# Transformer layer with causal multi-head attention and an eight-expert gated feed-forward

A Trainium2 kernel in raw Bass, and a series of changes to it. Each change is traced through the code, then its result is given.

The kernel runs three phases in turn, `project`, `attend` and `feed`, and each gives every engine its own instruction stream ordered by explicit semaphores. `project` normalises tiles of 512 rows, multiplies them by the query, key and value weights, and stores queries and keys as high and low parts in scratch DRAM. `attend` walks 16 groups of four heads: the PE interleaves 40 score units with 141 small items, from 137 of which the vector engine reduces row maxima, ACT takes exponentials, GpSimd masks the diagonal blocks, and the PE multiplies by the values and a column block of ones that yields the denominators. SP moves maxima, numerators, denominators and reciprocals through DRAM, while query, key and value stacks are double-buffered by group parity and `ps_m` has three banks. `feed` divides by the denominators, projects, routes and adds the eight experts, tile by tile.

## The inputs

The reference program's inputs, by name, type and shape:

~~~text
L0_attn_x: float32 [4, 2048, 256]
L0_attn_wq: float32 [256, 256]
L0_attn_bq: float32 [256]
L0_attn_wk: float32 [256, 256]
L0_attn_bk: float32 [256]
L0_attn_wv: float32 [256, 256]
L0_attn_bv: float32 [256]
L0_attn_wo: float32 [256, 256]
L0_attn_bo: float32 [256]
L0_ffn_Wg: float32 [8, 256, 256]
L0_ffn_Wu: float32 [8, 256, 256]
L0_ffn_Wd: float32 [8, 256, 256]
L0_ffn_Wr: float32 [256, 8]
L0_ffn_temperature: float32 [1]
~~~

## The kernel

This version passes the check below. Parts that the changes do not touch are left out, as marked.

~~~python
import math
from contextlib import ExitStack
import concourse.bass as bass
from concourse import mybir
F32 = mybir.dt.float32
F32R = mybir.dt.float32r
BF16 = mybir.dt.bfloat16
ALU = mybir.AluOpType
ACT = mybir.ActivationFunctionType
AX_X = mybir.AxisListType.X
P = 128
B, S, D = 4, 2048, 256
H, HD = 16, 16
E, I = 8, 256
KT = D // P
TILE = 512
BLOCKS = TILE // P
TILES_B = S // TILE
TILES = B * TILES_B
G = 4
GROUPS_B = H // G
GROUPS = B * GROUPS_B
VW = 2 * HD
EPS = 1e-5
LOW = -3.0e38
def wait_apart(engine, sem, value, passed):
    engine.wait_ge(sem, value)
    engine.sem_inc(passed, 1)
class Tally:
    def __init__(self, sem, per_tile):
        self.sem, self.per_tile, self.count = sem, per_tile, 0
    def start(self):
        self.count = 0
    def up(self, instruction):
        instruction.then_inc(self.sem, 1)
        self.count += 1
    def wait(self, engine, tile):
        engine.wait_ge(self.sem, tile * self.per_tile + self.count)
    def end(self):
        assert self.count == self.per_tile, (self.count, self.per_tile)
# ... lines 41 to 66 left out
LN_CHAIN = 4 + 4 + 5
def project(nc, ident, x_in, wq, bq, wk, bk, wv, bv, q_hi, q_lo, k_hi, k_lo, v_all):
    with ExitStack() as ctx:
        def sb(name, shape, dt=F32):
            return ctx.enter_context(nc.sbuf_tensor("pr_" + name, shape, dt))
        def sem(name):
            return ctx.enter_context(nc.semaphore("pr_" + name))
# ... lines 74 to 86 left out
        ps_T = [ctx.enter_context(nc.psum_tensor(f"pr_psT{m}", [P, TILE], F32)) for m in range(KT)]
        ps_qk = [ctx.enter_context(nc.psum_tensor(f"pr_psqk{m}", [P, TILE], F32)) for m in range(4)]
        ps_v = [ctx.enter_context(nc.psum_tensor(f"pr_psv{m}", [P, 2, D], F32)) for m in range(2)]
# ... lines 90 to 104 left out
        STORES = 4 + BLOCKS
        block = ctx.enter_context(nc.Block())
        @block.sync
        def _(sp):
            for n, w in enumerate((wq, wk, wv)):
                sp.dma_start(w_sb[:, n], w.rearrange("(k p) n -> p k n", p=P)).then_inc(consts, 16)
            for n, bias in enumerate((bq, bk)):
                sp.dma_start(bias_col[:, n], bias.rearrange("(k p) -> p k", p=P),
                             allow_slow_non_contiguous=True).then_inc(consts, 16)
            for n in range(2):
                sp.dma_start(bv_row[:, n], bv.rearrange("(a n) -> a n", a=1).to_broadcast([P, D])).then_inc(consts, 16)
            for k in range(2):
                sp.sem_inc(stored[k], 16 * STORES)
                sp.dma_start(x_t[k][:], x_in[k * TILE:(k + 1) * TILE, :].rearrange(
                    "(j p) d -> p j d", p=P)).then_inc(x_landed[k], 16)
            def store(b, t, j, k):
                sp.wait_ge(lo_ready, t * 4 + 4)
                sp.wait_ge(v_ready, t * 2 + 4)
                rows, cols = bass.ds(b * D, D), bass.ds(j * (2 * TILE) + k * TILE, TILE)
                for dram, tile, m in ((q_hi, qk_h, 0), (q_lo, qk_l, 0), (k_hi, qk_h, 2), (k_lo, qk_l, 2)):
                    sp.dma_start(dram[rows, cols].rearrange("(m p) n -> p m n", p=P),
                                 tile[k][:, m:m + 2].bitcast(F32)).then_inc(stored[k], 16)
                for i in range(BLOCKS):
                    sp.dma_start(
                        v_all[bass.ds(b * GROUPS_B, GROUPS_B),
                              bass.ds(j * (2 * TILE) + (k * TILE + i * P), P), :].rearrange("g p n -> p g n"),
                        v_t[k][:, i].rearrange("p (g h) n -> p g (h n)", h=G)).then_inc(stored[k], 16)
            def pair(b, j, load):
                for k in range(2):
                    t = b * TILES_B + j * 2 + k
                    if load:
                        sp.wait_ge(xn_ready, t * BLOCKS + BLOCKS)
                        sp.dma_start(x_t[k][:], x_in[bass.ds(b * S + j * (2 * TILE) + (k + 2) * TILE, TILE), :].rearrange(
                            "(j p) d -> p j d", p=P)).then_inc(x_landed[k], 16)
                    store(b, t, j, k)
            with sp.Fori(0, B - 1) as b:
                with sp.Fori(0, TILES_B // 2) as j:
                    pair(b, j, True)
            for j in range(TILES_B // 2):
                pair(B - 1, j, j < TILES_B // 2 - 1)
            for k in range(2):
                sp.wait_ge(stored[k], 16 * STORES * (TILES // 2 + 1))
        @block.gpsimd
        def _(pool):
            for k in range(2):
                pool.memset(v_t[k][:], 1.0).then_inc(ones, 1)
            with pool.Fori(0, B) as b:
                with pool.Fori(0, TILES_B // 2) as j:
                    for k in range(2):
                        t = b * TILES_B + j * 2 + k
                        n = b * (TILES_B // 2) + j
                        pool.wait_ge(stored[k], n * (16 * STORES) + 16 * STORES)
                        for m in range(4):
                            pool.wait_ge(hi_ready, t * 4 + m + 1)
                            pool.tensor_tensor(qk_l[k][:, m], qk_f[k][:, m], qk_h[k][:, m].bitcast(F32),
                                               ALU.subtract).then_inc(lo_ready, 1)
        @block.scalar
        def _(act):
            def root(t):
                act.wait_ge(var_ready, t + 1)
                act.activation(small[:, 1, :], small[:, 0, :], ACT.Sqrt).then_inc(std_ready, 1)
            def transposed(t, k):
                for m in range(KT):
                    act.wait_ge(xT_psum, t * KT + m + 1)
                    act.activation(xnT[k][:, m], ps_T[m][:], ACT.Identity).then_inc(xT_ready, 1)
            def with_bias(t, k, nth, after):
                act.wait_ge(stored[k], nth * (16 * STORES) + 16 * STORES)
                for m in range(4):
                    act.wait_ge(qk_psum, t * 4 + m + 1)
                    act.activation(qk_f[k][:, m], ps_qk[m][:], ACT.Identity,
                                   bias=bias_col[:, m // 2, m % 2:m % 2 + 1]).then_inc(qk_full, 1)
                    if m == 1 and after:
                        root(t + 1)
                if after:
                    transposed(t + 1, 1 - k)
            act.sem_inc(qk_full, 4)
            act.wait_ge(consts, 16 * 7)
            root(0)
            transposed(0, 0)
            with act.Fori(0, TILES // 2 - 1) as it:
                for k in range(2):
                    with_bias(it * 2 + k, k, it, True)
            for k in range(2):
                with_bias(TILES - 2 + k, k, TILES // 2 - 1, k == 0)
        @block.vector
        def _(dve):
            chain = Tally(chain_sem, LN_CHAIN)
            def normalise(t, k, nth):
                dve.wait_ge(x_landed[k], nth * 16 + 16)
                chain.start()
                ln_variance(dve, chain, t, passed, x_t[k], stats, moments, small, var_ready)
                ln_root(dve, chain, t, small, var_ready, std_ready)
                chain.end()
                ln_scale(dve, x_t[k], moments, small, xn[k], xn_ready)
            def tile(t, k, nth, after):
                if after:
                    normalise(t + 1, 1 - k, nth + k)
                dve.wait_ge(stored[k], nth * (16 * STORES) + 16 * STORES)
                for m in range(4):
                    dve.wait_ge(qk_full, t * 4 + m + 5)
                    dve.tensor_copy(qk_h[k][:, m], qk_f[k][:, m]).then_inc(hi_ready, 1)
                for m in range(2):
                    dve.wait_ge(v_psum, t * 2 + m + 1)
                    dve.tensor_tensor(
                        v_t[k][:, 2 * m:2 * m + 2, :, 0:HD].rearrange("p j h c -> p (j h) c"),
                        ps_v[m][:].rearrange("p j (h c) -> p (j h) c", c=HD),
                        bv_row[:].rearrange("p j (h c) -> p (j h) c", c=HD), ALU.add).then_inc(v_ready, 1)
            dve.sem_inc(v_ready, 2)
            dve.wait_ge(consts, 16 * 7)
            dve.wait_ge(ones, 2)
            normalise(0, 0, 0)
            with dve.Fori(0, TILES // 2 - 1) as it:
                for k in range(2):
                    tile(it * 2 + k, k, it, True)
            for k in range(2):
                tile(TILES - 2 + k, k, TILES // 2 - 1, k == 0)
        @block.tensor
        def _(pe):
            def transpose(t, k):
                pe.wait_ge(xn_ready, t * BLOCKS + BLOCKS)
                for m in range(KT):
                    for j in range(BLOCKS):
                        ins = pe.transpose(ps_T[m][:, j * P:(j + 1) * P], xn[k][:, j, m * P:(m + 1) * P], ident[:])
                    ins.then_inc(xT_psum, 1)
            def tile(t, k, after):
                pe.wait_ge(xT_ready, t * KT + KT)
                for m in range(4):
                    pe.wait_ge(qk_full, t * 4 + m + 1)
                    for c in range(KT):
                        ins = pe.matmul(ps_qk[m][:], w_sb[:, m // 2, c, (m % 2) * P:(m % 2 + 1) * P],
                                        xnT[k][:, c], start=(c == 0), stop=(c == KT - 1))
                    ins.then_inc(qk_psum, 1)
                if after:
                    transpose(t + 1, 1 - k)
                for m in range(2):
                    pe.wait_ge(v_ready, t * 2 + m + 1)
                    for j in range(2):
                        for c in range(KT):
                            ins = pe.matmul(ps_v[m][:, j], xnT[k][:, c, (2 * m + j) * P:(2 * m + j + 1) * P],
                                            w_sb[:, 2, c], start=(c == 0), stop=(c == KT - 1))
                    ins.then_inc(v_psum, 1)
            pe.wait_ge(consts, 16 * 7)
            transpose(0, 0)
            with pe.Fori(0, TILES // 2 - 1) as it:
                for k in range(2):
                    tile(it * 2 + k, k, True)
            tile(TILES - 2, 0, True)
            tile(TILES - 1, 1, False)
UNITS = [(j, kb, max(0, kb - BLOCKS * j) * P) for j in reversed(range(TILES_B)) for kb in range(BLOCKS * (j + 1))]
LAST = {max(u for u, x in enumerate(UNITS) if x[0] == j): j for j in range(TILES_B)}
NU = len(UNITS)
AHEAD = 2
RING = 4
QB = S // P
LATER = 4
EXTRA = 16
BANKS = 3
KMAX = P - 2
KSCORE = P
def max_items():
    items = []
    for j in reversed(range(TILES_B)):
        for h in range(0, G, 2):
            for head in (h, h + 1):
                items.append(("chunk", j, j, [(head, 3, 0, 4 * P)]))
                items.append(("chunk", j, j, [(head, 2, 0, 3 * P), (head, 0, 3 * P, P)]))
            pair = [(h, 1, 0, 2 * P), (h + 1, 1, 2 * P, 2 * P)]
            items += [("chunk", j, j, [x]) for x in pair] if (j, h) == (0, 0) else [("chunk", j, j, pair)]
        for c in reversed(range(j)):
            items += [("chunk", j, c, [(h, i, 0, TILE)]) for i in range(BLOCKS) for h in range(G)]
    for j in range(TILES_B):
        last = max(y for y, x in enumerate(items) if x[0] == "chunk" and x[1] == j)
        items.insert(min(last + 1 + LATER, len(items)), ("rows", j))
    return items
ITEMS = max_items()
NI = len(ITEMS)
EARLY = ITEMS.index(("rows", TILES_B - 1)) + 1 + EXTRA
LAST_CHUNK = {max(y for y, x in enumerate(ITEMS) if x[0] == "chunk" and x[1] == j): j for j in range(TILES_B)}
assert NI % BANKS == 0
RECIPROCALS = 20
def item_plan():
    items = [(0, y) for y in range(EARLY, NI)] + [(1, y) for y in range(EARLY)]
    def vector_time(y):
        return 900 if ITEMS[y][0] == "rows" else TILE + 120
    pieces = [w for u in UNITS for w in (2 * (TILE - u[2]), 2 * (TILE - u[2]), 4 * (TILE - u[2]))]
    whole, plan, at, done, spent = sum(vector_time(y) for _, y in items), [], 0, 0, 0
    for w in pieces:
        at += w
        piece = []
        while done < len(items) and spent <= whole * at / sum(pieces):
            piece.append(items[done])
            spent += vector_time(items[done][1])
            done += 1
        plan.append(piece)
    return plan
def sums(dram, n):
    return dram[bass.ds(n * G, G), :].rearrange("h (a n) -> (h a) n", n=G * S // P)
def attend(nc, ident, q_hi, q_lo, k_hi, k_lo, v_all, m_all, num_all, den_all, rec_all):
    with ExitStack() as ctx:
        def sb(name, shape, dt=F32):
            return ctx.enter_context(nc.sbuf_tensor("at_" + name, shape, dt))
        def sem(name):
            return ctx.enter_context(nc.semaphore("at_" + name))
        q_st = [sb(f"q{k}", [KSCORE, G, S], F32R) for k in range(2)]
        k_st = [sb(f"k{k}", [KSCORE, G, S], F32R) for k in range(2)]
        v_st = [sb(f"v{k}", [P, QB, G * VW]) for k in range(2)]
        probs = [sb(f"probs{r}", [P, G, TILE]) for r in range(RING)]
        mask = sb("mask", [P, P], BF16)
        ident16 = sb("ident16", [P, P], BF16)
        part = sb("part", [P, TILES_B, G, BLOCKS, TILES_B])
        row_max = sb("row_max", [P, G, BLOCKS])
        max_h = sb("max_h", [P, G * BLOCKS], F32R)
        neg_max = sb("neg_max", [P, TILES_B, 2, G * BLOCKS])
        max_rows = sb("max_rows", [P, P], F32R)
        o_sb = [sb(f"o{k}", [P, TILE]) for k in range(2)]
        den = sb("den", [P, G * S // P])
        ps_s = [ctx.enter_context(nc.psum_tensor(f"at_pss{m}", [P, 2, TILE], F32)) for m in range(2)]
        ps_m = [ctx.enter_context(nc.psum_tensor(f"at_psm{m}", [P, TILE], F32)) for m in range(BANKS)]
        ps_o = ctx.enter_context(nc.psum_tensor("at_pso", [P, TILE], F32))
        mask_zero = sem("mask_zero")
        passed_dve, passed_pool, passed_sp = sem("passed_dve"), sem("passed_pool"), sem("passed_sp")
        init = sem("init")
        landed = [[sem(f"landed{k}{c}") for c in range(TILES_B)] for k in range(2)]
        v_landed = [sem(f"v_landed{k}") for k in range(2)]
        item_psum = sem("item_psum")
        item_done = sem("item_done")
        max_step = sem("max_step")
        rows_saved = sem("rows_saved")
        rows_landed = [sem(f"rows_landed{j}") for j in range(TILES_B)]
        score_psum = sem("score_psum")
        exp_ready = sem("exp_ready")
        masked = sem("masked")
        unit_done = sem("unit_done")
        o_ready = sem("o_ready")
        o_stored = [sem(f"o_stored{k}") for k in range(2)]
        den_landed = sem("den_landed")
        rec_ready, rec_saved = sem("rec_ready"), sem("rec_saved")
        block = ctx.enter_context(nc.Block())
        QUARTER = 8 * 16
        MAX_STEPS = 4
        STORED = 2 * G * 16
        def load_quarter(sp, n, k, c):
            cols = slice(c * TILE, (c + 1) * TILE)
            rows = bass.ds(n * (G * HD), G * HD)
            for stack, halves in ((q_st[k], (q_hi, q_hi, q_lo, q_lo)), (k_st[k], (k_hi, k_lo, k_hi, k_lo))):
                for slot, dram in enumerate(halves):
                    sp.dma_start(stack[slot * HD:(slot + 1) * HD, :, cols].bitcast(F32),
                                 dram[rows, cols].rearrange("(h r) n -> r h n", r=HD)).then_inc(landed[k][c], 16)
        def load_v(sp, n, k):
            for c in range(TILES_B):
                sp.dma_start(v_st[k][:, c * BLOCKS:(c + 1) * BLOCKS],
                             v_all[bass.ds(n, 1), c * TILE:(c + 1) * TILE, :].rearrange(
                                 "a (i p) n -> p (a i) n", p=P)).then_inc(v_landed[k], 16)
        @block.sync
        def _(sp):
            def store_maxima(n, k, j):
                nth = n * TILES_B + (TILES_B - 1 - j)
                done = n * NI + (ITEMS.index(("rows", j)) + 1)
                wait_apart(sp, item_done, done, passed_sp)
                rows = bass.ds(n * P + j * (P // TILES_B), P // TILES_B)
                sp.dma_start(m_all[rows, :], max_rows[j * (P // TILES_B):(j + 1) * (P // TILES_B)].bitcast(F32)).then_inc(rows_saved, 16)
                wait_apart(sp, rows_saved, nth * 16 + 16 * (TILES_B + 1), passed_sp)
                sp.dma_start(q_st[k][KMAX:KSCORE, :, j * TILE:(j + 1) * TILE].bitcast(F32),
                             m_all[rows, :].rearrange("(a h i) n -> a h (i n)", a=2, h=G)).then_inc(rows_landed[j], 16)
            def next_quarter(n, k, c):
                last = max(u for u, x in enumerate(UNITS) if x[0] == c)
                wait_apart(sp, score_psum, n * (2 * NU) + 2 * (last + 1), passed_sp)
                load_quarter(sp, n + 2, k, c)
            def store_output(n, j):
                wait_apart(sp, o_ready, n * TILES_B + (TILES_B - j + 1), passed_sp)
                for h in range(G):
                    sp.dma_start(num_all[bass.ds(n * (G * HD) + h * HD, HD), j * TILE:(j + 1) * TILE],
                                 o_sb[j % 2][h * VW:h * VW + HD]).then_inc(o_stored[j % 2], 16)
                    sp.dma_start(den_all[bass.ds(n * G + h, 1), j * TILE:(j + 1) * TILE],
                                 o_sb[j % 2][h * VW + HD:h * VW + HD + 1]).then_inc(o_stored[j % 2], 16)
            def load_sums(n):
                for m in range(2):
                    wait_apart(sp, o_stored[m], n * (2 * STORED) + 3 * STORED, passed_sp)
                if not isinstance(n, int) or n > 0:
                    wait_apart(sp, rec_saved, n * 16, passed_sp)
                sp.dma_start(den[:], sums(den_all, n)).then_inc(den_landed, 16)
            def store_reciprocals(n):
                wait_apart(sp, rec_ready, n + 1, passed_sp)
                sp.dma_start(sums(rec_all, n), den[:]).then_inc(rec_saved, 16)
            def group(n, k, load=True, after=True, very_first=False):
                store_maxima(n, k, 2)
                if load:
                    next_quarter(n, k, 3)
                store_output(n, 3)
                if not very_first:
                    load_sums(n - 1)
                store_maxima(n, k, 1)
                store_maxima(n, k, 0)
                if load:
                    next_quarter(n, k, 2)
                store_output(n, 2)
                if not very_first:
                    store_reciprocals(n - 1)
                if load:
                    next_quarter(n, k, 1)
                if after:
                    store_maxima(n + 1, 1 - k, 3)
                store_output(n, 1)
                if load:
                    next_quarter(n, k, 0)
                store_output(n, 0)
                if load:
                    load_v(sp, n + 2, k)
            sp.wait_ge(init, 8)
            for n in range(2):
                for c in reversed(range(TILES_B)):
                    load_quarter(sp, n, n, c)
                load_v(sp, n, n)
            store_maxima(0, 0, 3)
            group(0, 0, very_first=True)
            group(1, 1)
            with sp.Fori(1, GROUPS // 2 - 1) as it:
                for k in range(2):
                    group(it * 2 + k, k)
            group(GROUPS - 2, 0, load=False)
            group(GROUPS - 1, 1, load=False, after=False)
            sp.wait_ge(rec_saved, 16 * (GROUPS - 1))
            for k in range(2):
                sp.wait_ge(o_stored[k], STORED * (2 * GROUPS + 1))
        @block.gpsimd
        def _(pool):
            pool.memset(mask[:], 0.0).then_inc(mask_zero, 1)
            pool.wait_ge(mask_zero, 1)
            pool.affine_select(out=mask[:], in_=mask[:], compare_op=ALU.is_ge, fill=LOW,
                               base=0, pattern=[[-1, P]], channel_multiplier=1).then_inc(init, 1)
            with pool.Fori(0, GROUPS) as n:
                for u, (j, kb, first) in enumerate(UNITS):
                    if kb < BLOCKS * j:
                        continue
                    wait_apart(pool, exp_ready, n * (2 * NU) + 2 * (u + 1), passed_pool)
                    diagonal = probs[u % RING][:, :, first:first + P]
                    pool.affine_select(out=diagonal, in_=diagonal, compare_op=ALU.is_ge, fill=0.0, base=0,
                                       pattern=[[0, G], [1, P]], channel_multiplier=-1).then_inc(masked, 1)
        @block.scalar
        def _(act):
            def exponentials(n, u):
                _, _, first = UNITS[u]
                for half in range(2):
                    act.wait_ge(score_psum, n * (2 * NU) + 2 * u + half + 1)
                    act.activation(probs[u % RING][:, 2 * half:2 * half + 2, first:], ps_s[half][:, :, first:],
                                   ACT.Exp, scale=HD ** -0.5).then_inc(exp_ready, 1)
            def group(n, after=True):
                for u in range(NU):
                    if u + AHEAD < NU:
                        exponentials(n, u + AHEAD)
                    elif after:
                        exponentials(n + 1, u + AHEAD - NU)
                    if u in LAST:
                        j = LAST[u]
                        act.wait_ge(unit_done, n * NU + u + 1)
                        act.wait_ge(o_stored[j % 2], n * (2 * STORED) + STORED * ((TILES_B - 1 - j) // 2 + 1))
                        act.activation(o_sb[j % 2][:], ps_o[:], ACT.Copy).then_inc(o_ready, 1)
            act.sem_inc(o_ready, 1)
            for k in range(2):
                act.sem_inc(o_stored[k], STORED)
            for u in range(AHEAD):
                exponentials(0, u)
            with act.Fori(0, GROUPS - 1) as n:
                group(n)
            group(GROUPS - 1, after=False)
        @block.vector
        def _(dve):
            dve.sem_inc(rows_saved, 16 * TILES_B)
            dve.memset(neg_max[:], 0.0).then_inc(init, 1)
            dve.memset(part[:], LOW).then_inc(init, 1)
            dve.tensor_copy(ident16[:], ident[:]).then_inc(init, 1)
            for k in range(2):
                dve.memset(q_st[k][4 * HD:, :, :].bitcast(F32), 0.0).then_inc(init, 1)
                dve.memset(k_st[k][4 * HD:, :, :].bitcast(F32), 1.0).then_inc(init, 1)
            dve.wait_ge(init, 8)
            def turn_over(n):
                dve.wait_ge(den_landed, n * 16 + 16)
                dve.reciprocal(den[:], den[:]).then_inc(rec_ready, 1)
            def group(n, reciprocals=True):
                for y, item in enumerate(ITEMS):
                    if y == RECIPROCALS and reciprocals:
                        turn_over(n - 2)
                    if item[0] == "rows":
                        j = item[1]
                        rows = slice(j * (P // TILES_B), (j + 1) * (P // TILES_B))
                        dve.wait_ge(rows_saved, n * (16 * TILES_B) + 16 * (TILES_B - j))
                        dve.wait_ge(item_psum, n * NI + y + 1)
                        dve.tensor_copy(max_rows[rows], ps_m[y % BANKS][rows, 0:P]).then_inc(item_done, 1)
                        continue
                    _, j, c, segments = item
                    dve.wait_ge(item_psum, n * NI + y + 1)
                    _, i, first, width = segments[0]
                    if width == segments[-1][3]:
                        h = segments[0][0]
                        dve.tensor_reduce(part[:, j, h:h + len(segments), i, c], ps_m[y % BANKS][:, first:first + len(segments) * width].rearrange(
                            "p (a n) -> p a n", n=width), AX_X, ALU.max).then_inc(item_done, 1)
                    else:
                        for h, i, first, width in segments:
                            ins = dve.tensor_reduce(part[:, j, h, i, c:c + 1], ps_m[y % BANKS][:, first:first + width], AX_X, ALU.max)
                        ins.then_inc(item_done, 1)
                    if y not in LAST_CHUNK:
                        continue
                    steps = n * (TILES_B * MAX_STEPS) + (TILES_B - 1 - j) * MAX_STEPS
                    dve.wait_ge(item_done, n * NI + y + 1)
                    dve.tensor_reduce(row_max[:].rearrange("p h i -> p (h i)"), part[:, j].rearrange("p h i c -> p (h i) c"), AX_X, ALU.max).then_inc(max_step, 1)
                    dve.wait_ge(max_step, steps + 1)
                    row = row_max[:].rearrange("p h i -> p (h i)")
                    dve.tensor_scalar(max_h[:], row, -1.0, None, ALU.mult).then_inc(max_step, 1)
                    dve.wait_ge(max_step, steps + 2)
                    dve.tensor_copy(neg_max[:, j, 0], max_h[:].bitcast(F32)).then_inc(max_step, 1)
                    dve.scalar_tensor_tensor(out=neg_max[:, j, 1], in0=row, scalar=-1.0, in1=max_h[:].bitcast(F32),
                                             op0=ALU.mult, op1=ALU.subtract).then_inc(max_step, 1)
            for n in range(2):
                group(n, reciprocals=False)
            with dve.Fori(2, GROUPS) as n:
                group(n)
            turn_over(GROUPS - 2)
        @block.tensor
        def _(pe):
            def scores(n, k, u, half, very_first=False):
                j, kb, first = UNITS[u]
                if kb == 0 and half == 0:
                    pe.wait_ge(rows_landed[j], n * 16 + 16)
                if not very_first:
                    pe.wait_ge(exp_ready, n * (2 * NU) + (2 * u - 1 + half))
                for h in (2 * half, 2 * half + 1):
                    ins = pe.matmul(ps_s[half][:, h % 2, first:], k_st[k][:, h, kb * P:(kb + 1) * P],
                                    q_st[k][:, h, j * TILE + first:(j + 1) * TILE], start=True, stop=True)
                ins.then_inc(score_psum, 1)
            def item(n, k, pair, y):
                if y >= BANKS or not (isinstance(n, int) and n == 0):
                    pe.wait_ge(item_done, n * NI + (y - BANKS + 1))
                if ITEMS[y][0] == "rows":
                    j = ITEMS[y][1]
                    pe.wait_ge(max_step, n * (TILES_B * MAX_STEPS) + (TILES_B - j) * MAX_STEPS)
                    pe.transpose(ps_m[y % BANKS][:, 0:P], neg_max[:].rearrange("p j a n -> p (j a n)"), ident[:]).then_inc(item_psum, 1)
                    return
                _, j, c, segments = ITEMS[y]
                if j == TILES_B - 1 and segments[0][:2] == ((0, 3) if c == j else (0, 0)):
                    pe.wait_ge(landed[k][c], pair * QUARTER + QUARTER)
                for h, i, first, width in segments:
                    query = (j * BLOCKS + i) * P
                    ins = pe.matmul(ps_m[y % BANKS][:, first:first + width], q_st[k][0:KMAX, h, query:query + P],
                                    k_st[k][0:KMAX, h, c * TILE:c * TILE + width], start=True, stop=c < j)
                    if c == j:
                        ins = pe.matmul(ps_m[y % BANKS][:, first + width - P:first + width], ident16[:], mask[:],
                                        start=False, stop=True)
                ins.then_inc(item_psum, 1)
            def times_v(n, k, pair, u):
# ... lines 554 to 556 left out
                if kb == 0:
                    pe.wait_ge(o_ready, n * TILES_B + (TILES_B - j))
                if kb >= BLOCKS * j:
                    pe.wait_ge(masked, n * (TILES_B * BLOCKS) + (TILES_B - 1 - j) * BLOCKS + kb - BLOCKS * j + 1)
                else:
                    pe.wait_ge(exp_ready, n * (2 * NU) + 2 * (u + 1))
                for h in range(G):
                    ins = pe.matmul(ps_o[h * VW:(h + 1) * VW, first:], v_st[k][:, kb, h * VW:(h + 1) * VW],
                                    probs[u % RING][:, h, first:], start=kb == 0, stop=u in LAST)
                ins.then_inc(unit_done, 1)
            plan = item_plan()
            def group(n, k, pair, after=True):
                for u in range(NU):
                    for piece in range(3):
                        if piece == 2:
                            times_v(n, k, pair, u)
                        elif u + AHEAD < NU:
                            scores(n, k, u + AHEAD, piece)
                        elif after:
                            scores(n + 1, 1 - k, u + AHEAD - NU, piece)
                        for later, y in plan[3 * u + piece]:
                            if not later:
                                item(n, k, pair, y)
                            elif after:
                                item(n + 1, 1 - k, pair + k, y)
            pe.wait_ge(init, 8)
            for y in range(EARLY):
                item(0, 0, 0, y)
            for u in range(AHEAD):
                for half in range(2):
                    scores(0, 0, u, half, very_first=u == 0)
            with pe.Fori(0, GROUPS // 2 - 1) as it:
                for k in range(2):
                    group(it * 2 + k, k, it)
            group(GROUPS - 2, 0, GROUPS // 2 - 1)
            group(GROUPS - 1, 1, GROUPS // 2 - 1, after=False)
CENTER = 1.0 / math.e
LOWER = 0.5 - math.log(4.0 / 3.0)
UPPER = 0.5
SLICES = E * I // P
SE = SLICES // E
PASSES = ((0, 0), (0, 1), (1, 0))
STAGES = 4
HRING = 2 * SE
WEIGH_STEPS = 35
def feed(nc, ident, x_in, num_all, den_all, rec_all, wo, bo, wr, temperature, wg, wu, wd, out):
    with ExitStack() as ctx:
        def sb(name, shape, dt=F32):
            return ctx.enter_context(nc.sbuf_tensor("fe_" + name, shape, dt))
        def sem(name):
            return ctx.enter_context(nc.semaphore("fe_" + name))
        def ps(name, shape):
            return ctx.enter_context(nc.psum_tensor("fe_ps" + name, shape, F32))
# ... lines 610 to 616 left out
        num = sb("num", [P, KT, TILE])
        den = sb("den", [P, G * S // P])
        rec = sb("rec", [P, KT, TILE])
        x_t = sb("x", [P, BLOCKS, D])
# ... lines 621 to 642 left out
        low_ready = sem("low_ready")
        x_landed, num_landed, den_landed = sem("x_landed"), sem("num_landed"), sem("den_landed")
        rec_ready = sem("rec_ready")
        rec_saved = sem("rec_saved")
        rec_landed = sem("rec_landed")
# ... lines 648 to 651 left out
        chain_sem = sem("ln_chain")
        passed, passed_pool, passed_sp = sem("passed"), sem("passed_pool"), sem("passed_sp")
        var_ready, std_ready, x2_ready = sem("var_ready"), sem("std_ready"), sem("x2_ready")
        xT_psum = sem("xT_psum")
# ... lines 656 to 670 left out
        PAIRS = TILES // 2 - 1
        @block.sync
        def _(sp):
            def load(b, i, t):
                if not isinstance(t, int) or t > 0:
                    sp.wait_ge(x1_ready, t * 2)
                    sp.wait_ge(y_psum, t * 2)
                for h in range(H):
                    row = (h * HD) % P
                    sp.dma_start(rec[row:row + HD, h * HD // P, :],
                                 rec_all[bass.ds(b * H + h, 1), i * TILE:(i + 1) * TILE].to_broadcast([HD, TILE])).then_inc(rec_landed, 16)
                sp.dma_start(num[:], num_all[bass.ds(b * D, D), i * TILE:(i + 1) * TILE].rearrange(
                    "(c p) n -> p c n", p=P)).then_inc(num_landed, 16)
                sp.dma_start(x_t[:], x_in[bass.ds(t * TILE, TILE), :].rearrange("(j p) d -> p j d", p=P)).then_inc(x_landed, 16)
            def store(t, k):
                sp.wait_ge(added, t * (2 * E) + 2 * E)
                sp.dma_start(out[bass.ds(t * TILE, TILE), :].rearrange("(j p) d -> p j d", p=P), x1[k][:]).then_inc(out_stored[k], 16)
# ... lines 688 to 691 left out
            load(0, 0, 0)
            sp.dma_start(den[:], sums(den_all, GROUPS - 1)).then_inc(den_landed, 16)
            for e in range(E):
                if e >= STAGES:
                    sp.wait_ge(low_ready, e - STAGES + 1)
                for n, matrix in enumerate((wg, wu, wd)):
                    sp.dma_start(stage[e % STAGES][:, n], matrix[e].rearrange("(c p) i -> p c i", p=P)).then_inc(staged[e % STAGES], 16)
            sp.wait_ge(rec_ready, 1)
            sp.dma_start(sums(rec_all, GROUPS - 1), den[:]).then_inc(rec_saved, 16)
            sp.wait_ge(rec_saved, 16)
            for t in range(1, TILES_B):
# ... lines 703 to 715 left out
        def _(pool):
            def divided(t):
                pool.wait_ge(x_landed, t * 16 + 16)
                pool.tensor_tensor(x_t[:], x_t[:], bo_row[:].unsqueeze(1).to_broadcast([P, BLOCKS, D]),
                                   ALU.add).then_inc(xb_ready, 1)
                pool.wait_ge(num_landed, t * 16 + 16)
                pool.wait_ge(rec_landed, t * (16 * H) + 16 * H)
                for c in range(KT):
                    pool.tensor_tensor(num[:, c], num[:, c], rec[:, c], ALU.mult).then_inc(att_ready, 1)
            def split(t, k):
                for c in range(KT):
                    wait_apart(pool, xT_ready, t * KT + c + 1, passed_pool)
                    pool.tensor_copy(x2_s[k][0][:, c], x2_f[:, c]).then_inc(x2_split, 1)
                    pool.wait_ge(x2_split, t * (2 * KT) + 2 * c + 1)
                    pool.tensor_tensor(x2_s[k][1][:, c], x2_f[:, c], x2_s[k][0][:, c].bitcast(F32), ALU.subtract).then_inc(x2_split, 1)
            def low(e):
                pool.wait_ge(high_ready, e + 1)
                pool.tensor_tensor(w_ex[1][:, e], stage[e % STAGES][:], w_ex[0][:, e].bitcast(F32), ALU.subtract).then_inc(low_ready, 1)
            pool.wait_ge(consts, 16 * 4)
            divided(0)
            low(0)
            low(1)
            split(0, 0)
            for e in range(2, E):
                low(e)
            divided(1)
            split(1, 1)
            with pool.Fori(0, PAIRS) as it:
                for k in range(2):
                    t = it * 2 + (k + 2)
                    divided(t)
                    split(t, k)
        @block.scalar
        def _(act):
# ... lines 750 to 762 left out
            def exp_dist(t, k):
                act.wait_ge(z_ready, t * 2 + 2)
                act.activation(w[k][:], dist[:], ACT.Exp, scale=-1.0 / 0.1).then_inc(exps, 1)
                act.activation(fb[:], dist[:], ACT.Exp, scale=-1.0 / 0.3).then_inc(exps, 1)
            def tile(t, k, very_first=False, after=True):
                for s in range(SLICES):
                    act.wait_ge(gu_psum, t * SLICES + s + 1)
# ... lines 770 to 796 left out
        def _(dve):
# ... lines 798 to 800 left out
            def do(t, instruction):
                step.up(instruction)
                step.wait(dve, t)
            def over(column):
                return column.unsqueeze(2).to_broadcast([P, BLOCKS, E])
# ... lines 806 to 816 left out
            def distance(t):
# ... lines 818 to 824 left out
                dve.scalar_tensor_tensor(out=dist[:], in0=inh[:], scalar=-1.0, in1=inh[:], op0=ALU.mult, op1=ALU.max).then_inc(z_ready, 1)
            def largest(t, mask):
                do(t, dve.tensor_reduce(total[:], rest[:], AX_X, ALU.max))
                do(t, tt(mask[:], rest[:], over(total[:]), ALU.is_equal))
# ... lines 829 to 848 left out
            def weights(t, k):
# ... lines 850 to 855 left out
                step.end()
            def hidden(t, s, very_first):
                g, r = t * SLICES + s, s % HRING
                if not (very_first and s < 2):
# ... lines 860 to 867 left out
                tt(h_s[r][1][:], h_f[s % 2][:], h_s[r][0][:].bitcast(F32), ALU.subtract).then_inc(h_low, 1)
            def add_expert(t, k, e, very_first=False):
                for m in range(2):
                    dve.wait_ge(down_psum, t * (2 * E) + 2 * e + m + 1)
# ... lines 872 to 876 left out
                    ins.then_inc(added, 1)
            def tile(t, k, stored, very_first=False, after=True):
                for s in range(SLICES):
                    hidden(t, s, very_first)
# ... lines 881 to 906 left out
            dve.wait_ge(consts, 16 * 4)
            dve.reciprocal(temp_r[:], temp[:]).then_inc(w_ready, 1)
            for e in range(E):
                dve.memset(order[:, :, e], float(E - e)).then_inc(w_ready, 1)
# ... lines 911 to 920 left out
            zone_weights(0, 0)
            dve.wait_ge(den_landed, 16)
            dve.reciprocal(den[:], den[:]).then_inc(rec_ready, 1)
            tile(0, 0, None, very_first=True)
            with dve.Fori(0, PAIRS) as it:
# ... lines 926 to 930 left out
        def _(pe):
# ... lines 932 to 948 left out
            def router(t):
# ... lines 950 to 954 left out
                ins.then_inc(r_psum, 1)
            def gate_up(t, k, s, very_first=False):
                e, i = s // SE, (s % SE) * P
                if s == 0:
# ... lines 959 to 968 left out
                ins.then_inc(gu_psum, 1)
            def down(t, e, very_first):
                pe.wait_ge(h_low, t * SLICES + SE * (e + 1))
                for m in range(2):
# ... lines 973 to 980 left out
                    ins.then_inc(down_psum, 1)
            def tile(t, k, very_first=False, after=True):
                for e in range(E):
                    for s in range(SE * (e + 1), SE * (e + 2)):
# ... lines 985 to 1006 left out
def build(nc, x, wq, bq, wk, bk, wv, bv, wo, bo, wg, wu, wd, wr, temperature, out):
    def scratch(name, shape):
        return nc.dram_tensor(name, shape, F32, kind="Internal").ap()
# ... lines 1010 to 1015 left out
    with ExitStack() as ctx:
        ident = ctx.enter_context(nc.sbuf_tensor("ident", [P, P], F32))
        made = ctx.enter_context(nc.semaphore("ident_made"))
        with nc.Block() as block:
            @block.gpsimd
            def _(pool):
                pool.memset(ident[:], 0.0).then_inc(made, 1)
                pool.wait_ge(made, 1)
                pool.affine_select(out=ident[:], in_=ident[:], compare_op=ALU.not_equal, fill=1.0, base=0,
                                   pattern=[[-1, P]], channel_multiplier=1).then_inc(made, 1)
                pool.wait_ge(made, 2)
        project(nc, ident, x_in, wq, bq, wk, bk, wv, bv, q_hi, q_lo, k_hi, k_lo, v_all)
        attend(nc, ident, q_hi, q_lo, k_hi, k_lo, v_all, m_all, num_all, den_all, rec_all)
        feed(nc, ident, x_in, num_all, den_all, rec_all, wo, bo, wr, temperature, wg, wu, wd, y_out)
_INS = ["L0_attn_x", "L0_attn_wq", "L0_attn_bq", "L0_attn_wk", "L0_attn_bk", "L0_attn_wv", "L0_attn_bv",
        "L0_attn_wo", "L0_attn_bo", "L0_ffn_Wg", "L0_ffn_Wu", "L0_ffn_Wd", "L0_ffn_Wr", "L0_ffn_temperature"]
def kernel(**inputs):
# ... lines 1033 to 1038 left out
    for name in _INS:
        a = _np.ascontiguousarray(inputs[name])
        arrays[f"in_{name}_dram"] = a
        args.append(nc.dram_tensor(f"in_{name}_dram", a.shape, _mybir.dt.from_np(a.dtype), kind="ExternalInput").ap())
    args.append(nc.dram_tensor("out_0_dram", (B, S, D), _mybir.dt.float32, kind="ExternalOutput").ap())
# ... lines 1044 to 1047 left out
~~~

## The check

Each version is built for the chip and then run in the instruction-level simulator with its race detector on. The run must end, and the outputs must be finite and agree with the reference within bounds. A version can fail by a data race (a PSUM bank conflict among them), a semaphore race, a deadlock, NaN or inf, wrong values, a read of memory that it has not written, or a refusal by the build. The simulator fills memory that was never written with NaN and refuses most reads of bytes that still belong to an earlier tile.

## Change 1, to the kernel above

~~~diff
--- before.py
+++ after.py
@@ -257,8 +257,8 @@
 RING = 4
 QB = S // P
 LATER = 4
-EXTRA = 16
 BANKS = 3
+RECIPROCALS = 80
 KMAX = P - 2
 KSCORE = P
 def max_items():
@@ -278,12 +278,13 @@
     return items
 ITEMS = max_items()
 NI = len(ITEMS)
-EARLY = ITEMS.index(("rows", TILES_B - 1)) + 1 + EXTRA
+FIRST_ROWS = ITEMS.index(("rows", TILES_B - 1)) + 1
 LAST_CHUNK = {max(y for y, x in enumerate(ITEMS) if x[0] == "chunk" and x[1] == j): j for j in range(TILES_B)}
 assert NI % BANKS == 0
-RECIPROCALS = 20
+RECIPROCALS = ITEMS.index(("rows", 1)) - 1
+ITEMS_BY = 0.93
 def item_plan():
-    items = [(0, y) for y in range(EARLY, NI)] + [(1, y) for y in range(EARLY)]
+    items = [(0, y) for y in range(FIRST_ROWS, NI)] + [(1, y) for y in range(FIRST_ROWS)]
     def vector_time(y):
         return 900 if ITEMS[y][0] == "rows" else TILE + 120
     pieces = [w for u in UNITS for w in (2 * (TILE - u[2]), 2 * (TILE - u[2]), 4 * (TILE - u[2]))]
@@ -291,7 +292,7 @@
     for w in pieces:
         at += w
         piece = []
-        while done < len(items) and spent <= whole * at / sum(pieces):
+        while done < len(items) and (spent <= whole * at / (ITEMS_BY * sum(pieces)) or at == sum(pieces)):
             piece.append(items[done])
             spent += vector_time(items[done][1])
             done += 1
@@ -379,12 +380,12 @@
                                  o_sb[j % 2][h * VW + HD:h * VW + HD + 1]).then_inc(o_stored[j % 2], 16)
             def load_sums(n):
                 for m in range(2):
-                    wait_apart(sp, o_stored[m], n * (2 * STORED) + 3 * STORED, passed_sp)
+                    sp.wait_ge(o_stored[m], n * (2 * STORED) + 3 * STORED)
                 if not isinstance(n, int) or n > 0:
                     wait_apart(sp, rec_saved, n * 16, passed_sp)
                 sp.dma_start(den[:], sums(den_all, n)).then_inc(den_landed, 16)
             def store_reciprocals(n):
-                wait_apart(sp, rec_ready, n + 1, passed_sp)
+                sp.wait_ge(rec_ready, n + 1)
                 sp.dma_start(sums(rec_all, n), den[:]).then_inc(rec_saved, 16)
             def group(n, k, load=True, after=True, very_first=False):
                 store_maxima(n, k, 2)
@@ -477,13 +478,11 @@
                 dve.memset(q_st[k][4 * HD:, :, :].bitcast(F32), 0.0).then_inc(init, 1)
                 dve.memset(k_st[k][4 * HD:, :, :].bitcast(F32), 1.0).then_inc(init, 1)
             dve.wait_ge(init, 8)
-            def turn_over(n):
-                dve.wait_ge(den_landed, n * 16 + 16)
-                dve.reciprocal(den[:], den[:]).then_inc(rec_ready, 1)
-            def group(n, reciprocals=True):
+            def group(n, very_first=False):
                 for y, item in enumerate(ITEMS):
-                    if y == RECIPROCALS and reciprocals:
-                        turn_over(n - 2)
+                    if y == RECIPROCALS and not very_first:
+                        dve.wait_ge(den_landed, n * 16)
+                        dve.reciprocal(den[:], den[:]).then_inc(rec_ready, 1)
                     if item[0] == "rows":
                         j = item[1]
                         rows = slice(j * (P // TILES_B), (j + 1) * (P // TILES_B))
@@ -514,11 +513,9 @@
                     dve.tensor_copy(neg_max[:, j, 0], max_h[:].bitcast(F32)).then_inc(max_step, 1)
                     dve.scalar_tensor_tensor(out=neg_max[:, j, 1], in0=row, scalar=-1.0, in1=max_h[:].bitcast(F32),
                                              op0=ALU.mult, op1=ALU.subtract).then_inc(max_step, 1)
-            for n in range(2):
-                group(n, reciprocals=False)
-            with dve.Fori(2, GROUPS) as n:
+            group(0, very_first=True)
+            with dve.Fori(1, GROUPS) as n:
                 group(n)
-            turn_over(GROUPS - 2)
         @block.tensor
         def _(pe):
             def scores(n, k, u, half, very_first=False):
@@ -580,7 +577,7 @@
                             elif after:
                                 item(n + 1, 1 - k, pair + k, y)
             pe.wait_ge(init, 8)
-            for y in range(EARLY):
+            for y in range(FIRST_ROWS):
                 item(0, 0, 0, y)
             for u in range(AHEAD):
                 for half in range(2):
~~~

This shortens the prologue to FIRST_ROWS items, paces item_plan by ITEMS_BY, takes each group's reciprocals one group later instead of two, and makes three SP waits plain. Two things are to be checked: whether SP can issue load_sums(n - 1) without needing any vector item from RECIPROCALS of group n onward, and whether the plain waits in load_sums and store_reciprocals order their DMAs on den.

`ITEMS` has 141 entries, with the `rows` items of tiles 3, 2, 1 and 0 at 62, 105, 132 and 140, so the second assignment makes `RECIPROCALS` 131. Held there, the vector engine has finished 131 items of group n. On SP, `load_sums(n - 1)` follows `store_maxima(n, k, 2)`, which asks for 106 of them, and `store_output(n, 3)`, which needs `times_v` of unit 15. `item_plan` puts item 105 in unit 9, ahead of the unit-16 scores, and nothing past item 127 before that `times_v`; item 127 asks for 125 finished items. Item 62 of the next group falls in unit 35, ahead of its first scores in unit 38. SP needs no item from 131 onward.

`load_sums(n - 1)` asks `o_stored` for n * 256 + 128. For index 0 that is every increment issued so far. For index 1, ACT waited for the same count before the `o_ready` behind `store_output(n, 3)`. `store_reciprocals(n - 1)` asks for `rec_ready` n, raised by the n-th reciprocal. The Trainium skill (DMA: Bandwidth & Descriptors) places a wait on the issuing sequencer before dispatch, so both plain waits order their DMAs.

Verdict: it passes the check.

Result: the version passed the check.

## Change 2, on top of change 1

~~~diff
--- before.py
+++ after.py
@@ -281,7 +281,6 @@
 FIRST_ROWS = ITEMS.index(("rows", TILES_B - 1)) + 1
 LAST_CHUNK = {max(y for y, x in enumerate(ITEMS) if x[0] == "chunk" and x[1] == j): j for j in range(TILES_B)}
 assert NI % BANKS == 0
-RECIPROCALS = ITEMS.index(("rows", 1)) - 1
 ITEMS_BY = 0.93
 def item_plan():
     items = [(0, y) for y in range(FIRST_ROWS, NI)] + [(1, y) for y in range(FIRST_ROWS)]
~~~

This deletes the second assignment of RECIPROCALS, so the vector engine takes the reciprocals at item 80 instead of just before the rows item of tile 1. Two things are to be checked: whether the PE can finish the work behind store_output(n, 3) with item_done held at item 80, and whether store_maxima(n, k, 2) needs only items that come before the wait on den_landed.

`RECIPROCALS` keeps the value 80, so in group 1 the vector engine finishes items 0 to 79 and then waits for `den_landed` 16. `item_done` stands at 141 + 80 = 221. On the PE, item y waits for `n * NI + (y - BANKS + 1)`, which is 141 + y - 2, so item 82 can pass and item 83, asking for 222, cannot. `item_plan` puts item 83 in unit 4 after its second score piece. The PE stops there, before `times_v` of unit 4, so `unit_done` never reaches 40 + 16 and the output behind `store_output(1, 3)` is never made.

`store_maxima(1, 1, 2)` asks for `item_done` 141 + 106 = 247, because the `rows` item of tile 2 is entry 105. Items 80 to 105 all lie after the vector engine's wait. SP meets this call first: it opens `group`, ahead of `store_output` and `load_sums`.

The circle is closed. The vector engine waits for the DMA in `load_sums(0)`, SP cannot reach that call until `item_done` is 247, and `item_done` stays at 221 until the vector engine moves. The kernel deadlocks in group 1.

Verdict: it deadlocks.

Result: the version deadlocked.

~~~text
DeadlockException: Deadlock detected!
simulate(): machine quiescent with 25 timeline(s) still parked — deadlock:
  Core 0: DVE waits for SP, SP waits for DVE.
  The program has branches, so an instruction said to be still to come may never run.
  Core 0: DVE is stuck at I-3461 (Reciprocal, kernel.py:484): at_den_landed (Sem150) is 0 and must be >= 16. SP I-1153 (DMACopy, kernel.py:385) would add 16, but comes 23 instructions after I-1126, where SP is stuck; 4 more instructions would add to it.
  Core 0: SP is stuck at I-1126 (EventSemaphore, just before kernel.py:365): at_item_done (Sem136) is 221 and must be >= 247. DVE I-3117 (TensorReduce, kernel.p
~~~

## Change 3, to the kernel above

~~~diff
--- before.py
+++ after.py
@@ -321,9 +321,10 @@
         ps_s = [ctx.enter_context(nc.psum_tensor(f"at_pss{m}", [P, 2, TILE], F32)) for m in range(2)]
         ps_m = [ctx.enter_context(nc.psum_tensor(f"at_psm{m}", [P, TILE], F32)) for m in range(BANKS)]
         ps_o = ctx.enter_context(nc.psum_tensor("at_pso", [P, TILE], F32))
-        mask_zero = sem("mask_zero")
         passed_dve, passed_pool, passed_sp = sem("passed_dve"), sem("passed_pool"), sem("passed_sp")
         init = sem("init")
+        pool_made = sem("pool_made")
+        DVE_MADE, EVEN_MADE, ALL_MADE = 4, 3, 5
         landed = [[sem(f"landed{k}{c}") for c in range(TILES_B)] for k in range(2)]
         v_landed = [sem(f"v_landed{k}") for k in range(2)]
         item_psum = sem("item_psum")
@@ -410,11 +411,12 @@
                 store_output(n, 0)
                 if load:
                     load_v(sp, n + 2, k)
-            sp.wait_ge(init, 8)
             for n in range(2):
                 for c in reversed(range(TILES_B)):
                     load_quarter(sp, n, n, c)
                 load_v(sp, n, n)
+            sp.wait_ge(init, DVE_MADE)
+            sp.wait_ge(pool_made, ALL_MADE)
             store_maxima(0, 0, 3)
             group(0, 0, very_first=True)
             group(1, 1)
@@ -428,10 +430,17 @@
                 sp.wait_ge(o_stored[k], STORED * (2 * GROUPS + 1))
         @block.gpsimd
         def _(pool):
-            pool.memset(mask[:], 0.0).then_inc(mask_zero, 1)
-            pool.wait_ge(mask_zero, 1)
+            pool.memset(mask[:], 0.0).then_inc(pool_made, 1)
+            pool.wait_ge(pool_made, 1)
             pool.affine_select(out=mask[:], in_=mask[:], compare_op=ALU.is_ge, fill=LOW,
-                               base=0, pattern=[[-1, P]], channel_multiplier=1).then_inc(init, 1)
+                               base=0, pattern=[[-1, P]], channel_multiplier=1).then_inc(pool_made, 1)
+            pool.wait_ge(pool_made, 2)
+            pool.memset(k_st[0][4 * HD:, :, :].bitcast(F32), 1.0).then_inc(pool_made, 1)
+            pool.wait_ge(pool_made, EVEN_MADE)
+            pool.memset(q_st[1][4 * HD:, :, :].bitcast(F32), 0.0).then_inc(pool_made, 1)
+            pool.wait_ge(pool_made, EVEN_MADE + 1)
+            pool.memset(k_st[1][4 * HD:, :, :].bitcast(F32), 1.0).then_inc(pool_made, 1)
+            pool.wait_ge(pool_made, ALL_MADE)
             with pool.Fori(0, GROUPS) as n:
                 for u, (j, kb, first) in enumerate(UNITS):
                     if kb < BLOCKS * j:
@@ -473,10 +482,8 @@
             dve.memset(neg_max[:], 0.0).then_inc(init, 1)
             dve.memset(part[:], LOW).then_inc(init, 1)
             dve.tensor_copy(ident16[:], ident[:]).then_inc(init, 1)
-            for k in range(2):
-                dve.memset(q_st[k][4 * HD:, :, :].bitcast(F32), 0.0).then_inc(init, 1)
-                dve.memset(k_st[k][4 * HD:, :, :].bitcast(F32), 1.0).then_inc(init, 1)
-            dve.wait_ge(init, 8)
+            dve.memset(q_st[0][4 * HD:, :, :].bitcast(F32), 0.0).then_inc(init, 1)
+            dve.wait_ge(init, DVE_MADE)
             def turn_over(n):
                 dve.wait_ge(den_landed, n * 16 + 16)
                 dve.reciprocal(den[:], den[:]).then_inc(rec_ready, 1)
@@ -566,6 +573,8 @@
                 ins.then_inc(unit_done, 1)
             plan = item_plan()
             def group(n, k, pair, after=True):
+                if k == 0:
+                    pe.wait_ge(pool_made, ALL_MADE)
                 for u in range(NU):
                     for piece in range(3):
                         if piece == 2:
@@ -579,7 +588,8 @@
                                 item(n, k, pair, y)
                             elif after:
                                 item(n + 1, 1 - k, pair + k, y)
-            pe.wait_ge(init, 8)
+            pe.wait_ge(init, DVE_MADE)
+            pe.wait_ge(pool_made, EVEN_MADE)
             for y in range(EARLY):
                 item(0, 0, 0, y)
             for u in range(AHEAD):
~~~

This moves three stack memsets to GpSimd under pool_made, issues the first loads before the SP's initialisation waits, and splits the PE's wait between its start and each even group. Two things are to be checked: whether DVE_MADE and EVEN_MADE cover all that the PE reads before its first group, and whether no PE read of q_st[1] or k_st[1] precedes the wait for ALL_MADE.

Before its first group the PE runs `item(0, 0, 0, y)` for 79 items and the scores of units 0 and 1. These read `q_st[0]`, `k_st[0]`, `ident16`, `mask`, `neg_max` and `ident`. Four vector instructions raise `init`, writing `neg_max`, `part`, `ident16` and `q_st[0]`, so `DVE_MADE`, 4, requires all of them. GpSimd waits for each count of `pool_made` before its next write, so `EVEN_MADE`, 3, means that the mask's memset, its `affine_select` and the memset of `k_st[0]` are complete. Partitions 0 to 63 come from loads awaited through `landed[0][c]`, and partitions 126 and 127 of the queries through `rows_landed[3]`. The two counts cover the other partitions of both stacks, `ident16`, `mask` and the memset of `neg_max`, whose later writes are awaited through `max_step`.

The prologue passes k = 0 throughout. The first use of index 1 is `scores(n + 1, 1 - k, ...)` or `item(n + 1, 1 - k, ...)` inside a `group` with k = 0, which opens with `pe.wait_ge(pool_made, ALL_MADE)`. That count, 5, includes the memsets of `q_st[1]` and `k_st[1]`. Every group with k = 1 follows one with k = 0 on the PE, so no such read precedes the wait. SP awaits 4 and 5 before `store_maxima`, and both are reached.

Verdict: it passes the check.

Result: the version passed the check.
